# A change to a kernel

A Trainium2 kernel in raw Bass. Each change is traced through the code before it is run; then its result is given, and at the end why.

## The inputs

From the reference program:

~~~python
kernel_name = 'mk_lm_tower_d1_tok_ids256_r4_24edc1'
~~~

The reference program's inputs, by name, type and shape:

~~~text
x: int32 [64, 128]
fside_BS_t: float32 [64, 128]
L0_tok_weight: float32 [64, 256]
L0_attn_Wq: float32 [64, 512]
L0_attn_Wk: float32 [64, 512]
L0_attn_Wv: float32 [64, 512]
L0_attn_Wo: float32 [512, 64]
L0_ffn_router_w1: float32 [64, 32]
L0_ffn_router_b1: float32 [32]
L0_ffn_router_w2: float32 [32, 6]
L0_ffn_router_b2: float32 [6]
L0_ffn_expert_w1: float32 [6, 64, 64]
L0_ffn_expert_b1: float32 [6, 64]
L0_ffn_expert_w2: float32 [6, 64, 64]
L0_ffn_expert_b2: float32 [6, 64]
L0_ffn_expert_w3: float32 [6, 64, 64]
L0_ffn_expert_b3: float32 [6, 64]
~~~

## The kernel

This version passes the check below. Parts that the changes do not touch are left out, as marked.

~~~python
from contextlib import ExitStack
import concourse.bass as bass
from concourse import mybir
F32 = mybir.dt.float32
F32R = mybir.dt.float32r
BF16 = mybir.dt.bfloat16
I32 = mybir.dt.int32
ALU = mybir.AluOpType
ACT = mybir.ActivationFunctionType
AX = mybir.AxisListType
P = 128
D = 64
HEADS = 8
NV = 256
VK = NV // P
NB = 64
S = 128
E = 6
PAIRS = E // 2
EPS = 1e-5
SCALE = float(D) ** 0.5
CG = 8
NG = NV // CG
FB = 16
NF = D // FB
UG = 8
UNITS = NF * NG // UG
UPF = NG // UG
GS_RING, G2_RING, BD_RING = 3, 4, 3
UH = UG // 2
NC = 16
BH = NB // 2
HEAD_ORDER = (0, 2, 4, 6, 1, 3, 5, 7)
T_BANKS = (2, 3, 4, 0)
BANK_ORDER = (0, 2, 1, 3)
QT = 4
TB = 8
STEPS = NB // TB
TOK = TB * S
HT = TOK // 2
RT = 15
LAG = 2
RING = 4
H_RING = 5
C_ID, C_IOTA, C_MASK, C_SEL, C_BM, C_TIE, C_CA, C_CB, C_END = (
    0, 128, 130, 138, 138 + 192, 334, 370, 370 + NC, 370 + 2 * NC)
A_BITS, B_BITS = 0x33, 0xCC
def home(r, m):
    return 4 * (m // 2) + 2 * r + m % 2
def build(nc, x_flat, x_t, consts, tab, wk, wqt, wvt, wo, rw1, rb1, rw2, rb2,
          w1, b1, w2, b2, w3, b3, out):
    vo_dram = nc.dram_tensor("vo_scratch", (NV, HEADS, D), F32, kind="Internal").ap()
    gate_dram = nc.dram_tensor("gate_scratch", (RING, E, TOK), F32, kind="Internal").ap()
    ids_dram = nc.dram_tensor("ids_scratch", (1, NB * S), BF16, kind="Internal").ap()
    with ExitStack() as ctx:
        def sem(name):
            return ctx.enter_context(nc.semaphore(name))
        def sb(name, shape, dt=F32, where=ctx):
            return where.enter_context(nc.sbuf_tensor(name, shape, dt))
        PS = ctx.enter_context(nc.psum_tensor("PS", [P, 8, 512], F32))
        cst = sb("cst", [P, C_END])
        ident = cst[:, C_ID:C_ID + P]
        table = sb("table", [P, VK, D])
        xt_i = sb("xt_i", [P, NB], I32)
        Htab = sb("Htab", [P, VK, NB, D])
        Hmid, Hlo = sb("Hmid", [P, VK, NB, D], BF16), sb("Hlo", [P, VK, NB, D], BF16)
        rb1_s = sb("rb1_s", [P, 1])
        rb2_s = sb("rb2_s", [P, E])
        R1 = sb("R1", [P, D // 2])
        R2 = sb("R2", [P, 4 * E])
        W1s = sb("W1s", [P, E * D])
        b1_s, nb2_s = sb("b1_s", [P, 2, PAIRS]), sb("nb2_s", [P, PAIRS])
        W2s = sb("W2s", [P, PAIRS, 2, D])
        W3s = sb("W3s", [P, PAIRS, D])
        BB = sb("BB", [D, 2, D], F32R)
        mhalf = sb("mhalf", [P, TB])
        xb = [sb(f"xb{i}", [P, TOK], BF16) for i in range(2)]
        att = ExitStack()
        A = sb("A", [P, NG // 2, NV], F32, att)
        VOr = sb("VOr", [P, NG // 2, D], F32, att)
        BD = [sb(f"BD{i}", [P, UH, QT, FB], F32, att) for i in range(BD_RING)]
# ... lines 82 to 84 left out
        b3f = sb("b3f", [D, D], F32, att)
        b3hi, b3lo = sb("b3hi", [D, D], F32R, att), sb("b3lo", [D, D], F32, att)
        b3t = sb("b3t", [D, 2, D], F32, att)
        selb2 = sb("selb2", [P, PAIRS, D], F32, att)
        lnt = sb("lnt", [P, 6, VK], F32, att)
        nT = sb("nT", [P, NV], F32, att)
        cnt = sb("cnt", [P, VK, NB], F32, att)
        Gs = [sb(f"Gs{i}", [P, QT, 2 * NV], F32, att) for i in range(GS_RING)]
        O1 = [sb(f"O1{i}", [P, 512], F32, att) for i in range(2)]
        rem = sb("rem", [P, VK, NB, FB], F32, att)
        G2 = [sb(f"G2{i}", [P, FB, NV], F32, att) for i in range(2)]
        setup = ExitStack()
        xc0 = sb("xc0", [P, VK, D], F32, setup)
        sq0 = sb("sq0", [P, VK, D], F32, setup)
        nn0 = sb("nn0", [P, VK, 2, D], F32, setup)
        wk_s = sb("wk_s", [P, 4, P], F32, setup)
        wqt_s = sb("wqt_s", [P, 4, P], F32, setup)
        wvt_s = sb("wvt_s", [P, 4, D], F32, setup)
        wo_s = sb("wo_s", [P, HEADS, D], F32, setup)
        WVO = sb("WVO", [P, HEADS, D], F32, setup)
        VOs = sb("VOs", [P, VK, HEADS * D], F32, setup)
        kT = sb("kT", [P, 4, NV], F32, setup)
        TS = sb("TS", [P, NG, CG, HEADS], F32, setup)
        xa, xc_ = sb("xa", [P, NB], I32, setup), sb("xc_", [P, NB], I32, setup)
        OHa, OHb = sb("OHa", [P, NB, NC], BF16, setup), sb("OHb", [P, NB, NC], BF16, setup)
        cnt_l = sb("cnt_l", [D, NC, BH], F32, setup)
        setup.close()
        G2 += [sb(f"G2{i}", [P, FB, NV], F32, att) for i in range(2, G2_RING)]
        att.close()
        OH = [sb(f"OH{i}", [P, VK, TOK], BF16) for i in range(2)]
        rem_s = [sb(f"rem_s{i}", [P, VK, TB, FB]) for i in range(2)]
        H2 = [sb(f"H2{i}", [P, TB, D]) for i in range(H_RING)]
        xc = sb("xc", [P, TB, D])
        sq = sb("sq", [P, TB, D])
        nrm = sb("nrm", [P, TB // 2, 2, D])
        st = sb("st", [P, 4, TB])
        X2 = [sb(f"X2{i}", [P, HT]) for i in range(RING)]
        RH = sb("RH", [P, TOK // 4])
        lg = sb("lg", [P, TB, E])
        lead, beats = sb("lead", [P, TB, E, E]), sb("beats", [P, TB, E, E])
        rank = sb("rank", [P, TB, E])
        ex, second, g1, both = (sb(n, [P, TB, E]) for n in ("ex", "second", "g1", "both"))
        gate = sb("gate", [P, TB, E])
        rt = sb("rt", [P, 8, TB])
        GT = [sb(f"GT{i}", [TB * E, P]) for i in range(2)]
        WB = [sb(f"WB{i}", [P, PAIRS, TOK]) for i in range(RING)]
        GG = [sb(f"GG{i}", [D, HT]) for i in range(RING)]
        GP = sb("GP", [D, HT], F32R)
        H1 = [sb(f"H1{q}", [P, TOK]) for q in range(PAIRS)]
        H2g = [sb(f"H2g{q}", [P, TOK]) for q in range(PAIRS)]
        OT = sb("OT", [P, HT])
        Y = [sb(f"Y{i}", [P, TB, D]) for i in range(2)]
# ... lines 137 to 144 left out
        vo_st, vo_ld = [sem(f"vo_st{k}") for k in range(VK)], [sem(f"vo_ld{k}") for k in range(VK)]
        oh_ready, cnt_ps, cnt_sb, cnt_ld = sem("oh_ready"), sem("cnt_ps"), sem("cnt_sb"), sem("cnt_ld")
        lg_ps, a_ready = sem("lg_ps"), sem("a_ready")
        bias_ps, sel_dve, bias_dve = sem("bias_ps"), sem("sel_dve"), sem("bias_dve")
        bd_ready, g_ps, gs_act, gs_dve = (sem(n) for n in ("bd_ready", "g_ps", "gs_act", "gs_dve"))
        sent = [[sem(f"sent{i}{j}") for j in range(4)] for i in range(GS_RING)]
        o_ps, o_sb, ot_ps, h_tab = (sem(n) for n in ("o_ps", "o_sb", "ot_ps", "h_tab"))
        x_ld = [sem(f"x_ld{i}") for i in range(2)]
        oh_b, h_ps, h_sb = sem("oh_b"), sem("h_ps"), sem("h_sb")
        rem_ok, mid_ok, lo_ok, cut_dve, cut_pool = (sem(n) for n in ("rem_ok", "mid_ok", "lo_ok", "cut_dve", "cut_pool"))
        ln_dve, ln_act, ln_pool = sem("ln_dve"), sem("ln_act"), sem("ln_pool")
        x_ps, x_sb, rh_ps, rh_sb = (sem(n) for n in ("x_ps", "x_sb", "rh_ps", "rh_sb"))
        rl_ps, rt_dve, ex_act, gate_ready, gt_ps, gt_sb = (sem(n) for n in (
            "rl_ps", "rt_dve", "ex_act", "gate_ready", "gt_ps", "gt_sb"))
        gate_st = [sem(f"gate_st{i}") for i in range(2)]
        wb_ld = [[sem(f"wb_ld{i}{q}") for q in range(PAIRS)] for i in range(RING)]
        gg_ld = [sem(f"gg_ld{i}") for i in range(RING)]
        gg_zero, gp_hi, gp_ready = sem("gg_zero"), sem("gp_hi"), sem("gp_ready")
        l1_ps, h1_sb, l2_ps, h2_sb, l3_ps, ot_sb, y_ps, y_sb = (sem(n) for n in (
            "l1_ps", "h1_sb", "l2_ps", "h2_sb", "l3_ps", "ot_sb", "y_ps", "y_sb"))
        y_st = [sem(f"y_st{i}") for i in range(2)]
        B_G, B_LG, B_O, B_OT = 0, 4, 4, 6
        B_H, B_X, B_L1, B_L2, B_Y = 0, 1, 3, 5, 7
        def x_load(eng, i):
            eng.dma_start(xb[i % 2][:], ids_dram[:, i * TOK:(i + 1) * TOK].broadcast_to([P, TOK]))\
               .then_inc(x_ld[i % 2], 16)
        def send_unit(eng, n):
            half = n // 2
            if half == 2 and n % 2 == 0:
                eng.wait_ge(cnt_ld, 32)
            if half >= G2_RING and n % 2 == 0:
                eng.wait_ge(o_ps, 4 * ((half - G2_RING) // 2 + 1))
            for m in BANK_ORDER:
                eng.wait_ge(gs_dve if m >= 2 else gs_act, 2 * n + m % 2 + 1)
                first = home(n % 2, m)
                eng.dma_start(G2[half % G2_RING][first::8, :, :],
                              Gs[n % GS_RING][:, m, :]).then_inc(sent[n % GS_RING][m], 16)
        def bank_sent(eng, n, m):
            eng.wait_ge(sent[n % GS_RING][m], 16 * (n // GS_RING + 1))
        def part_of(tab, i):
            return tab[:, :, i * TB:(i + 1) * TB, :].rearrange("p k b f -> p k (b f)")
        def upper(ap):
            return ap.bitcast(BF16).rearrange("p k b (f two) -> p k b f two", two=2)[:, :, :, :, 1]
        def last_of(ap, i):
            return ap[:, :, i * TB:(i + 1) * TB, (NF - 1) * FB:]
        def two_banks(b):
            return PS[:, b:b + 2, :].rearrange("p b n -> p (b n)")
        def l2_bank(q):
            return B_X if q == 2 else B_L2
        def contraction_after(n):
            fg, r = divmod(n, UPF)
            if fg == 0 or r < 2:
                return ()
            m = 4 * (fg - 1) + 2 * (r - 2)
            return (m, m + 1)
        def o_bank(m):
            return B_O + m % 2 if m < 4 * NF - 2 else B_G + m % 2
        def over(ap, n):
            return ap.unsqueeze(2).broadcast_to([ap.shape[0], ap.shape[1], n])
        def head_pair(ap, b):
            h = HEAD_ORDER[2 * b]
            return ap[:, :, :, h:h + 3:2].rearrange("p g c h -> p h g c")
        block = ctx.enter_context(nc.Block())
        @block.sync
        def _(sp):
            sp.dma_start(table[:], tab.rearrange("(k p) d -> p k d", p=P)).then_inc(ld_tab, 16)
            sp.dma_start(cst[:], consts).then_inc(ld_c, 16)
            for u in range(2):
                sp.dma_start(wk_s[u * D:(u + 1) * D], wk.rearrange("d (q m) -> d q m", m=P)).then_inc(ld_k, 16)
# ... lines 214 to 229 left out
            sp.wait_ge(cnt_sb, 2)
            for u in range(2):
                sp.dma_start(cnt[:, :, u * BH:(u + 1) * BH],
                             cnt_l[32 * u:32 * u + NC].rearrange("a (n k) b -> a n k b", k=VK)).then_inc(cnt_ld, 16)
            sp.wait_ge(ids_st, 16)
            x_load(sp, 0)
            x_load(sp, 1)
            sp.wait_ge(oh_b, VK)
            x_load(sp, 2)
            sp.wait_ge(oh_b, VK * 2)
            x_load(sp, 3)
            for i in range(STEPS + LAG):
                if i < STEPS:
                    if i + 4 < STEPS:
                        sp.wait_ge(oh_b, VK * (i + 3))
                        x_load(sp, i + 4)
                    sp.wait_ge(gt_sb, i + 1)
                    if i >= RING:
                        for q in range(PAIRS):
                            sp.wait_ge(wb_ld[i % RING][q], 32 * (i // RING))
                        sp.wait_ge(gg_ld[i % RING], 128 * (i // RING))
                    sp.dma_start(gate_dram[i % RING].rearrange("e (t k) -> t e k", k=S),
                                 GT[i % 2][:]).then_inc(gate_st[i % 2], 16)
                    sp.wait_ge(gate_st[i % 2], 16 * (i // 2 + 1))
                    if i >= RING:
                        sp.wait_ge(h2_sb, PAIRS * (i - RING + 1))
                        sp.wait_ge(gp_ready, i - RING + 1)
                    for q in range(PAIRS):
                        for e in range(2):
# ... lines 259 to 269 left out
                if i >= LAG:
                    s = i - LAG
                    sp.wait_ge(y_sb, s + 1)
                    sp.dma_start(out[s * TB:(s + 1) * TB].rearrange("t p f -> p t f"),
                                 Y[s % 2][:]).then_inc(y_st[s % 2], 16)
            for i in range(2):
                sp.wait_ge(y_st[i], 16 * (STEPS // 2))
        @block.gpsimd
        def _(pool):
            pool.memset(mhalf[:], -0.5).then_inc(const_ready, 1)
            for u in range(2):
                pool.dma_start(W2s[u * D:(u + 1) * D].rearrange("h q e f -> h (q e) f"),
                               w2.rearrange("e h f -> h e f")).then_inc(ld_w2, 16)
            pool.wait_ge(ln0, 4)
            pool.tensor_scalar(lnt[:, 2, :], lnt[:, 1, :], 1.0 / D, EPS, ALU.mult, ALU.add).then_inc(ln0_pool, 1)
            pool.wait_ge(ln0_pool, 1)
            pool.wait_ge(const_ready, 1)
            pool.tensor_tensor(lnt[:, 3, :], lnt[:, 2, :], mhalf[:, 0:VK], ALU.pow).then_inc(ln0_pool, 1)
            for n in range(UNITS):
                send_unit(pool, n)
            pool.wait_ge(o_ps, NF * 4)
            pool.wait_ge(h_tab, NF * 4 * VK)
            for i in range(RING):
                pool.memset(GG[i][:], 0.0).then_inc(gg_zero, 1)
            def cut(i):
                pool.tensor_tensor(rem_s[1][:], last_of(Htab[:], i), last_of(upper(Htab[:]), i), ALU.subtract)\
                    .then_inc(cut_pool, 1)
                pool.wait_ge(cut_pool, 3 * i - 2)
                pool.tensor_copy(last_of(Hmid[:], i), rem_s[1][:]).then_inc(cut_pool, 1)
                pool.wait_ge(cut_pool, 3 * i - 1)
                pool.tensor_tensor(last_of(Hlo[:], i), rem_s[1][:], last_of(Hmid[:], i), ALU.subtract)\
                    .then_inc(cut_pool, 1)
            def normalise(i):
                pool.wait_ge(ln_dve, 4 * i + 3)
                pool.wait_ge(cut_pool, 3 * min(i + 1, STEPS - 1))
                if i - 2 >= LAG:
                    pool.wait_ge(gp_ready, i - 1 - LAG)
                pool.tensor_scalar(st[:, 2, :], st[:, 1, :], EPS, None, ALU.add).then_inc(ln_pool, 1)
                pool.wait_ge(ln_pool, 2 * i + 1)
                pool.tensor_tensor(st[:, 3, :], st[:, 2, :], mhalf[:], ALU.pow).then_inc(ln_pool, 1)
            pool.wait_ge(gg_zero, RING)
            cut(1)
            normalise(0)
            pool.wait_ge(ln_pool, 2)
            cut(2)
            for i in range(STEPS + LAG):
                s = i - LAG
                if i + 1 < STEPS:
                    normalise(i + 1)
                if s >= 0:
                    pool.wait_ge(gp_hi, s + 1)
                    if i + 1 < STEPS:
                        pool.wait_ge(ln_pool, 2 * (i + 2))
                    elif s >= 1:
                        pool.wait_ge(gp_ready, s)
                    pool.tensor_tensor(GP[32:D], GG[s % RING][32:D], GP[32:D].bitcast(F32), ALU.subtract)\
                        .then_inc(gp_ready, 1)
                if i + 3 < STEPS:
                    if s >= 0:
                        pool.wait_ge(gp_ready, s + 1)
                    else:
                        pool.wait_ge(ln_pool, 2 * (i + 2))
                    cut(i + 3)
        @block.scalar
        def _(act):
            act.dma_start(xt_i[:], x_t).then_inc(ld_x, 16)
            act.dma_start(ids_i[:], x_flat.rearrange("o (b s) -> (o b) s", s=S)).then_inc(ld_ids, 16)
            act.dma_start(wvt_s[:], wvt.rearrange("(q p) d -> p q d", p=P)).then_inc(ld_v, 16)
            act.dma_start(wo_s[:], wo.rearrange("p (h o) -> p h o", o=D)).then_inc(ld_o, 16)
            act.dma_start(b1_s[:], b1).then_inc(ld_b, 16)
            act.dma_start(b2_s[:], b2).then_inc(ld_b, 16)
            act.dma_start(b3_s[:], b3).then_inc(ld_b, 16)
            act.dma_start(W3s[:], w3.rearrange("(q p) o -> p q o", p=P)).then_inc(ld_w3, 16)
            act.wait_ge(nT_ps, 1)
            act.activation(nT[:], PS[:, 6, 0:NV], ACT.Copy).then_inc(nT_sb, 1)
            act.wait_ge(wvo_ps, 1)
            for odd in range(2):
                act.activation(WVO[:, odd::2, :], PS[:, 5 + 2 * odd, 0:4 * D].rearrange("p (h o) -> p h o", o=D),
                               ACT.Copy).then_inc(wvo_sb, 1)
            for k in range(VK):
                act.wait_ge(vo_ps, k + 1)
                act.activation(VOs[:, k, :], PS[:, 6 + k, :], ACT.Copy).then_inc(vo_sb, 1)
            for b, n in ((0, 1), (1, 3)):
                act.wait_ge(t_ps, n)
# ... lines 354 to 360 left out
            def o_evac(m):
                act.wait_ge(o_ps, m + 1)
                if m >= 2:
                    act.wait_ge(ot_ps, m - 1)
                act.activation(O1[m % 2][:], PS[:, o_bank(m), :], ACT.Relu).then_inc(o_sb, 1)
            def middle(q, k):
                act.wait_ge(rem_ok, VK * q + k + 1)
                act.activation(Hmid[:, k, :, q * FB:(q + 1) * FB], rem[:, k], ACT.Copy).then_inc(mid_ok, 1)
            for n in range(UNITS):
                for j in (0, 1):
                    if n >= GS_RING:
                        bank_sent(act, n - GS_RING, j)
                    act.wait_ge(g_ps, QT * n + BANK_ORDER.index(j) + 1)
                    act.activation(Gs[n % GS_RING][:, j, :], PS[:, B_G + j, :], ACT.Copy).then_inc(gs_act, 1)
                if n % UPF in (1, 2) and n > 2 * UPF:
                    middle(n // UPF - 2, n % UPF - 1)
# ... lines 377 to 382 left out
            def relu1(s, q):
                act.wait_ge(l1_ps, PAIRS * s + q + 1)
                if s >= 1:
                    act.wait_ge(l2_ps, PAIRS * (s - 1) + q + 1)
                for u in range(2):
                    ins = act.activation(H1[q][:, u * HT:(u + 1) * HT], PS[:, B_L1 + u, :], ACT.Relu,
                                         bias=b1_s[:, u, q:q + 1])
                ins.then_inc(h1_sb, 1)
            def take_h(i):
                act.wait_ge(h_ps, i + 1)
                if i >= H_RING:
                    act.wait_ge(y_sb, i - H_RING + 1)
                act.activation(H2[i % H_RING][:].rearrange("p t f -> p (t f)"), PS[:, B_H, :], ACT.Copy)\
                   .then_inc(h_sb, 1)
            def gates_hi(s):
                act.wait_ge(gg_ld[s % RING], 128 * (s // RING + 1))
                if s >= 1:
                    act.wait_ge(l3_ps, s)
                act.activation(GP[:], GG[s % RING][:], ACT.Copy).then_inc(gp_hi, 1)
            def squares(i):
                act.wait_ge(ln_dve, 4 * i + 2)
                act.activation(sq[:], xc[:], ACT.Square, scale=1.0 / SCALE).then_inc(ln_act, 1)
            def rows_out(i):
                act.wait_ge(x_ps, i + 1)
                if i >= RING:
                    act.wait_ge(l1_ps, PAIRS * (i - RING + 1))
                act.activation(X2[i % RING][:], PS[:, B_X, :], ACT.Copy).then_inc(x_sb, 1)
            act.wait_ge(ld_b, 48)
            act.wait_ge(ld_r, 64)
# ... lines 412 to 415 left out
            for i in range(STEPS + LAG):
# ... lines 417 to 428 left out
                    act.wait_ge(rt_dve, RT * i + 4)
                    act.activation(ex[:], ex[:], ACT.Exp).then_inc(ex_act, 1)
                if b:
                    relu1(s, 2)
                if a:
                    act.wait_ge(rt_dve, RT * i + 11)
                    act.activation(rt[:, 5, :], rt[:, 4, :], ACT.Exp).then_inc(ex_act, 1)
                if 0 <= s + 1 < STEPS:
                    relu1(s + 1, 0)
                if i + 2 < STEPS:
                    take_h(i + 2)
                if ahead:
                    rows_out(i + 1)
                if b:
                    act.wait_ge(l3_ps, s + 1)
                    act.activation(OT[:], PS[:, B_Y, :], ACT.Copy).then_inc(ot_sb, 1)
                if a:
                    act.wait_ge(gt_ps, i + 1)
                    if i >= 2:
                        act.wait_ge(gate_st[i % 2], 16 * (i // 2))
                    act.activation(GT[i % 2][:], PS[0:TB * E, B_L2, 0:P], ACT.Copy).then_inc(gt_sb, 1)
        @block.tensor
        def _(pe):
# ... lines 452 to 502 left out
            def counts():
                pe.wait_ge(oh_ready, 2)
                pe.wait_ge(a_ready, 3)
                for b in range(BH):
                    for u in range(2):
                        ins = pe.matmul(PS[32 * u:32 * u + NC, 5, b * NC:(b + 1) * NC], OHa[:, u * BH + b, :],
                                        OHb[:, u * BH + b, :], start=True, stop=True)
                ins.then_inc(cnt_ps, 1)
            def bias():
                pe.wait_ge(sel_dve, 1)
                pe.wait_ge(ld_w3, 16)
                pe.wait_ge(a_ready, 4)
                for q in range(PAIRS):
                    ins = pe.matmul(PS[0:D, 6, 0:D], selb2[:, q, :], W3s[:, q, :], start=(q == 0), stop=(q == 2))
                ins.then_inc(bias_ps, 1)
            def unit(n):
# ... lines 519 to 522 left out
                for w in range(2):
                    for x in range(UH):
                        for i in BANK_ORDER:
                            if n >= 1 and w == 0 and x == 0:
                                pe.wait_ge(gs_dve if i >= 2 else gs_act, 2 * (n - 1) + i % 2 + 1)
                            rows = slice(32 * i, 32 * i + 32)
                            ins = pe.matmul(PS[32 * x:32 * x + 32, B_G + i, w * NV:(w + 1) * NV],
# ... lines 530 to 555 left out
            def turn(m):
                pe.wait_ge(o_sb, m + 1)
                if m >= 2:
                    pe.wait_ge(h_tab, VK * (m - 1))
                for x in range(4):
                    ins = pe.transpose(PS[:, B_OT + m % 2, x * P:(x + 1) * P], O1[m % 2][:, x * P:(x + 1) * P], ident)
                ins.then_inc(ot_ps, 1)
# ... lines 563 to 581 left out
            def gather(i):
                pe.wait_ge(oh_b, VK * (i + 1))
                if i == 0:
                    pe.wait_ge(lo_ok, VK * (NF - 1))
                    pe.wait_ge(h_tab, NF * 4 * VK)
                    pe.wait_ge(cut_dve, 3)
                else:
                    pe.wait_ge(cut_pool, 3 * i)
                if i >= 1:
                    pe.wait_ge(h_sb, i)
                high = upper(Htab[:])[:, :, i * TB:(i + 1) * TB].rearrange("p k b f -> p k (b f)")
                parts = (high, part_of(Hmid, i), part_of(Hlo, i))
                for t in range(TB):
                    for k in range(VK):
                        for x, part in enumerate(parts):
                            ins = pe.matmul(PS[:, B_H, t * D:(t + 1) * D], OH[i % 2][:, k, t * S:(t + 1) * S],
                                            part[:, k, t * D:(t + 1) * D], start=(k == 0 and x == 0),
                                            stop=(k == 1 and x == 2))
                ins.then_inc(h_ps, 1)
            def turn_rows(i):
                pe.wait_ge(ln_dve, 4 * i + 4)
                if i > LAG:
                    pe.wait_ge(h2_sb, PAIRS * (i - LAG))
                for j in range(TB // 2):
                    ins = pe.transpose(PS[:, B_X, j * P:(j + 1) * P], nrm[:, j].rearrange("p u d -> p (u d)"), ident)
                ins.then_inc(x_ps, 1)
            def hidden(i):
                pe.wait_ge(x_sb, i + 1)
                if i == 0:
                    pe.wait_ge(ld_r, 64)
                if i >= 1:
                    pe.wait_ge(rh_sb, i)
                for j in range(4):
                    rows = slice(j // 2 * D, j // 2 * D + D)
                    ins = pe.matmul(PS[32 * j:32 * j + 32, B_X + 1, 0:TOK // 4], R1[rows, :],
                                    X2[i % RING][rows, j % 2 * (HT // 2):(j % 2 + 1) * (HT // 2)],
                                    start=True, stop=True, skip_group_check=True)
                ins.then_inc(rh_ps, 1)
            def router(i):
                pe.wait_ge(rh_sb, i + 1)
                if i > LAG:
                    pe.wait_ge(y_sb, i - LAG)
                elif i >= 1:
                    pe.wait_ge(rt_dve, RT * (i - 1) + 1)
                for c in range(2):
                    ins = pe.matmul(PS[:, B_Y, c * 4 * E:(c + 1) * 4 * E], RH[:, c * P:(c + 1) * P], R2[:],
                                    start=True, stop=True)
                ins.then_inc(rl_ps, 1)
            def turn_gates(i):
                pe.wait_ge(gate_ready, i + 1)
                if i >= 1:
                    pe.wait_ge(gt_sb, i)
                if i >= LAG:
                    pe.wait_ge(h2_sb, PAIRS * (i - LAG + 1))
                pe.transpose(PS[0:TB * E, B_L2, 0:P], gate[:].rearrange("p t e -> p (t e)"), ident)\
                  .then_inc(gt_ps, 1)
            def layer1(s, q):
                if PAIRS * s + q >= 1:
                    pe.wait_ge(h1_sb, PAIRS * s + q)
                if s == 0 and q == 0:
                    pe.wait_ge(ld_w1, 16)
                for u in range(2):
                    rows = slice(u * D, (u + 1) * D)
                    ins = pe.matmul(PS[:, B_L1 + u, :], W1s[rows, q * P:(q + 1) * P], X2[s % RING][rows, :],
                                    start=True, stop=True)
                ins.then_inc(l1_ps, 1)
            def layer2(s, q):
                pe.wait_ge(h1_sb, PAIRS * s + q + 1)
                if s == 0 and q == 0:
                    pe.wait_ge(ld_w2, 32)
                if q == 0:
                    pe.wait_ge(gt_sb, min(s + LAG, STEPS))
                if q == 2:
                    pe.wait_ge(rh_sb, min(s + LAG + 1, STEPS))
                elif PAIRS * s + q >= 1:
                    pe.wait_ge(h2_sb, PAIRS * s + q)
                for u, e in ((0, 0), (0, 1), (1, 1), (1, 0)):
                    rows = slice((u ^ e) * D, (u ^ e) * D + D)
                    ins = pe.matmul(PS[e * D:(e + 1) * D, l2_bank(q) + u, :], W2s[rows, q, e, :],
                                    H1[q][rows, u * HT:(u + 1) * HT], start=True, stop=True, skip_group_check=True)
                ins.then_inc(l2_ps, 1)
            def layer3(s, q):
                pe.wait_ge(h2_sb, PAIRS * s + q + 1)
                if q == 0:
                    if s >= 1:
                        pe.wait_ge(y_sb, s)
                    if s + LAG < STEPS:
                        pe.wait_ge(rt_dve, RT * (s + LAG) + 1)
                for u in range(2):
                    ins = pe.matmul(PS[u * D:(u + 1) * D, B_Y, :], W3s[:, q, :], H2g[q][:, u * HT:(u + 1) * HT],
                                    start=(q == 0), stop=False, skip_group_check=True)
                if q == PAIRS - 1:
                    pe.wait_ge(gp_ready, s + 1)
                    ins = pe.matmul(PS[:, B_Y, :], BB[:].rearrange("p u o -> p (u o)"), GP[:], start=False, stop=True,
                                    skip_group_check=True)
                    ins.then_inc(l3_ps, 1)
            def turn_out(s):
                pe.wait_ge(ot_sb, s + 1)
                for j in range(4):
                    ins = pe.transpose(PS[:, B_Y, j * P:(j + 1) * P], OT[:, j * P:(j + 1) * P], ident)
                ins.then_inc(y_ps, 1)
            gather(0)
            gather(1)
            turn_rows(0)
            hidden(0)
            for i in range(STEPS + LAG):
                a, b, s, ahead = i < STEPS, i >= LAG, i - LAG, i + 1 < STEPS
                if b:
                    layer1(s, 1)
                    layer2(s, 0)
                if a:
                    router(i)
                if i + 2 < STEPS:
                    gather(i + 2)
                if b:
                    layer1(s, 2)
                    layer2(s, 1)
                    layer3(s, 0)
                    layer2(s, 2)
                if 0 <= s + 1 < STEPS:
                    layer1(s + 1, 0)
                if b:
# ... lines 704 to 715 left out
        def _(dve):
            dve.wait_ge(ld_tab, 16)
            dve.tensor_reduce(lnt[:, 0, :], table[:], AX.X, ALU.add).then_inc(ln0, 1)
            dve.wait_ge(ln0, 1)
            dve.scalar_tensor_tensor(out=xc0[:], in0=lnt[:, 0, :].unsqueeze(2).broadcast_to([P, VK, D]),
                                     scalar=-1.0 / D, in1=table[:], op0=ALU.mult, op1=ALU.add).then_inc(ln0, 1)
            dve.wait_ge(ln0, 2)
            dve.tensor_tensor(sq0[:], xc0[:], xc0[:], ALU.mult).then_inc(ln0, 1)
            dve.wait_ge(ln0, 3)
            dve.tensor_reduce(lnt[:, 1, :], sq0[:], AX.X, ALU.add).then_inc(ln0, 1)
            dve.wait_ge(ld_c, 16)
            dve.wait_ge(ld_x, 16)
            dve.tensor_scalar(xa[:], xt_i[:], A_BITS, None, ALU.bitwise_and).then_inc(x_bits, 1)
            dve.tensor_scalar(xc_[:], xt_i[:], B_BITS, None, ALU.bitwise_and).then_inc(x_bits, 1)
            for n, (oh, bits, at) in enumerate(((OHa, xa, C_CA), (OHb, xc_, C_CB))):
                dve.wait_ge(x_bits, n + 1)
                dve.tensor_tensor(oh[:], bits[:].unsqueeze(2).broadcast_to([P, NB, NC]),
                                  cst[:, at:at + NC].unsqueeze(1).broadcast_to([P, NB, NC]), ALU.is_equal)\
                   .then_inc(oh_ready, 1)
            dve.wait_ge(ld_ids, 16)
            dve.tensor_copy(ids_b[:], ids_i[:]).then_inc(ids_ok, 1)
            dve.wait_ge(ln0_pool, 2)
            for u in range(2):
                dve.tensor_tensor(nn0[:, :, u, :], xc0[:], lnt[:, 3, :].unsqueeze(2).broadcast_to([P, VK, D]),
                                  ALU.mult).then_inc(ln0, 1)
            dve.wait_ge(ld_b, 48)
            for q in range(PAIRS):
                ins = dve.tensor_scalar(selb2[:, q, :], cst[:, C_SEL + q * D:C_SEL + (q + 1) * D], b2_s[:, q:q + 1],
                                        None, ALU.mult)
            ins.then_inc(sel_dve, 1)
            dve.tensor_scalar(nb2_s[:], b2_s[:], -1.0, None, ALU.mult).then_inc(sel_dve, 1)
            for b in range(2):
                dve.wait_ge(k_ps, b + 1)
                dve.tensor_copy(kT[:, b::2, :], PS[:, b, :].rearrange("p (q c) -> p q c", c=NV)).then_inc(k_sb, 1)
            for b, n in ((2, 2), (3, 4)):
                dve.wait_ge(t_ps, n)
                dve.tensor_copy(head_pair(TS[:], b),
                                PS[:, T_BANKS[b], :].rearrange("p (h g c) -> p h g c", h=2, c=CG)).then_inc(t_dve, 1)
            def bd(n):
                fg, r = divmod(n, UPF)
                if fg == 0 and r % 2 == 0:
                    dve.wait_ge(vo_ld[r // 2], 32)
                if n >= BD_RING:
                    dve.wait_ge(g_ps, QT * (n - BD_RING + 1))
                vo = VOr[:, r * UH:(r + 1) * UH, fg * FB:(fg + 1) * FB]
                dve.tensor_tensor(BD[n % BD_RING][:], vo.unsqueeze(2).broadcast_to([P, UH, QT, FB]),
                                  cst[:, C_MASK:C_MASK + QT].unsqueeze(1).unsqueeze(3).broadcast_to([P, UH, QT, FB]),
                                  ALU.mult).then_inc(bd_ready, 1)
            def counts_out():
                dve.wait_ge(cnt_ps, 1)
                for u in range(2):
                    dve.tensor_copy(cnt_l[32 * u:32 * u + NC],
                                    PS[32 * u:32 * u + NC, 5, :].rearrange("a (b n) -> a n b", n=NC)).then_inc(cnt_sb, 1)
            def table_rows(m):
                fg, j = divmod(m, 4)
                dve.wait_ge(ot_ps, m + 1)
                for k in range(VK):
                    o = Htab[:, k].rearrange("p b (f2 u f) -> p f2 u f b", u=2, f=FB // 2)[:, fg, :, 2 * j:2 * j + 2, :]
                    e = table[:, k].rearrange("p (f2 u f) -> p f2 u f", u=2, f=FB // 2)[:, fg, :, 2 * j:2 * j + 2]
                    src = PS[:, B_OT + m % 2, :].rearrange("p (f k u b) -> p k u f b", k=VK, u=2, b=NB)[:, k]
                    dve.tensor_tensor(o, src, e.unsqueeze(3).broadcast_to([P, 2, 2, NB]), ALU.add).then_inc(h_tab, 1)
            def mixture_weights(n):
                if n == 0:
                    dve.wait_ge(bias_ps, 1)
                    dve.tensor_tensor(b3f[:], PS[0:D, 6, 0:D], b3_s[:], ALU.add).then_inc(bias_dve, 1)
                    dve.wait_ge(bias_dve, 1)
                    dve.tensor_copy(b3hi[:], b3f[:]).then_inc(bias_dve, 1)
                if n == 1:
                    dve.wait_ge(bias_dve, 2)
                    dve.tensor_tensor(b3lo[:], b3f[:], b3hi[:].bitcast(F32), ALU.subtract).then_inc(bias_dve, 1)
                    for u in range(2):
                        dve.tensor_scalar(b3t[:, u, :], b3hi[:].bitcast(F32), cst[0:D, C_BM + u:C_BM + u + 1], None,
                                          ALU.mult).then_inc(bias_dve, 1)
                if n == 2:
                    dve.wait_ge(bias_dve, 5)
                    for u in range(2):
                        dve.scalar_tensor_tensor(out=BB[:, u, :], in0=b3lo[:],
                                                 scalar=cst[0:D, C_BM + 2 + u:C_BM + 3 + u], in1=b3t[:, u, :],
                                                 op0=ALU.mult, op1=ALU.add).then_inc(bias_dve, 1)
            def remainder(q, k):
                f = slice(q * FB, (q + 1) * FB)
                dve.wait_ge(h_tab, VK * 4 * (q + 1))
                if q >= 1:
                    dve.wait_ge(lo_ok, VK * (q - 1) + k + 1)
                dve.tensor_tensor(rem[:, k], Htab[:, k, :, f], upper(Htab[:])[:, k, :, f], ALU.subtract)\
                   .then_inc(rem_ok, 1)
            def low(q, k):
                f = slice(q * FB, (q + 1) * FB)
                dve.wait_ge(mid_ok, VK * q + k + 1)
                dve.tensor_tensor(Hlo[:, k, :, f], rem[:, k], Hmid[:, k, :, f], ALU.subtract).then_inc(lo_ok, 1)
            bd(0)
            bd(1)
            for n in range(UNITS):
                for j in (2, 3):
# ... lines 810 to 825 left out
                for m in contraction_after(n):
                    if m % 4:
                        table_rows(m - 1)
            def one_hot_ids(i):
                dve.wait_ge(x_ld[i % 2], 16 * (i // 2 + 1))
                if i >= 2:
                    dve.wait_ge(h_ps, i - 1)
                for k in range(VK):
                    dve.tensor_scalar(OH[i % 2][:, k, :], xb[i % 2][:], cst[:, C_IOTA + k:C_IOTA + k + 1], None,
                                      ALU.is_equal).then_inc(oh_b, 1)
            table_rows(4 * (NF - 1) - 1)
            for k in range(VK):
# ... lines 838 to 842 left out
            for m in range(4 * (NF - 1), 4 * NF):
                table_rows(m)
            def cut():
                dve.wait_ge(h_tab, NF * 4 * VK)
                dve.tensor_tensor(rem_s[0][:], last_of(Htab[:], 0), last_of(upper(Htab[:]), 0), ALU.subtract)\
                   .then_inc(cut_dve, 1)
                dve.wait_ge(cut_dve, 1)
                dve.tensor_copy(last_of(Hmid[:], 0), rem_s[0][:]).then_inc(cut_dve, 1)
                dve.wait_ge(cut_dve, 2)
                dve.tensor_tensor(last_of(Hlo[:], 0), rem_s[0][:], last_of(Hmid[:], 0), ALU.subtract)\
                   .then_inc(cut_dve, 1)
            def centre(i):
                dve.wait_ge(h_sb, i + 1)
                dve.tensor_reduce(st[:, 0, :], H2[i % H_RING][:], AX.X, ALU.add).then_inc(ln_dve, 1)
                dve.wait_ge(ln_dve, 4 * i + 1)
                dve.scalar_tensor_tensor(out=xc[:], in0=over(st[:, 0, :], D), scalar=-1.0 / D,
                                         in1=H2[i % H_RING][:], op0=ALU.mult, op1=ALU.add).then_inc(ln_dve, 1)
            def variance(i):
                dve.wait_ge(ln_act, i + 1)
                dve.tensor_reduce(st[:, 1, :], sq[:], AX.X, ALU.add).then_inc(ln_dve, 1)
            def normalise(i):
                dve.wait_ge(ln_pool, 2 * i + 2)
                if i >= 1:
                    dve.wait_ge(x_ps, i)
                dve.tensor_tensor(nrm[:].rearrange("p j u d -> p u j d"), xc[:].rearrange("p (u j) d -> p u j d", u=2),
                                  over(st[:, 3, :], D).rearrange("p (u j) d -> p u j d", u=2), ALU.mult)\
                   .then_inc(ln_dve, 1)
            def gate2(s, q):
                dve.wait_ge(l2_ps, PAIRS * s + q + 1)
                dve.wait_ge(wb_ld[s % RING][q], 32 * (s // RING + 1))
                if s >= 1 and q == 0:
                    dve.wait_ge(l3_ps, s)
                dve.scalar_tensor_tensor(out=H2g[q][:], in0=two_banks(l2_bank(q)), scalar=nb2_s[:, q:q + 1],
                                         in1=WB[s % RING][:, q, :], op0=ALU.max, op1=ALU.mult).then_inc(h2_sb, 1)
            def count_it(ins):
                ins.then_inc(rt_dve, 1)
            def then(ins, n):
                ins.then_inc(rt_dve, 1)
                dve.wait_ge(rt_dve, n)
# ... lines 882 to 896 left out
            def two_best(i):
                n = RT * i
                dve.wait_ge(ex_act, 2 * i + 1)
                dve.wait_ge(rt_dve, n + 6)
                count_it(dve.scalar_tensor_tensor(out=second[:], in0=rank[:], scalar=1.0, in1=ex[:],
                                                  op0=ALU.is_equal, op1=ALU.mult))
                then(dve.tensor_reduce(rt[:, 1, :], ex[:], AX.X, ALU.add), n + 8)
                count_it(dve.tensor_reduce(rt[:, 3, :], second[:], AX.X, ALU.add))
                then(dve.reciprocal(rt[:, 2, :], rt[:, 1, :]), n + 10)
                count_it(dve.scalar_tensor_tensor(out=rt[:, 4, :], in0=rt[:, 3, :], scalar=-1.0, in1=rt[:, 2, :],
                                                  op0=ALU.add, op1=ALU.mult))
            def gates(i):
                n = RT * i
                dve.wait_ge(ex_act, 2 * i + 2)
                count_it(dve.scalar_tensor_tensor(out=g1[:], in0=rank[:], scalar=1.0, in1=over(rt[:, 5, :], E),
                                                  op0=ALU.is_equal, op1=ALU.mult))
                then(dve.tensor_scalar(rt[:, 6, :], rt[:, 5, :], 1.0, None, ALU.add), n + 13)
                count_it(dve.reciprocal(rt[:, 7, :], rt[:, 6, :]))
                then(dve.scalar_tensor_tensor(out=both[:], in0=rank[:], scalar=0.0, in1=g1[:],
                                              op0=ALU.is_equal, op1=ALU.add), n + 15)
                if i >= 1:
                    dve.wait_ge(gt_ps, i)
                dve.tensor_tensor(gate[:], both[:], over(rt[:, 7, :], E), ALU.mult).then_inc(gate_ready, 1)
            def result(s):
                dve.wait_ge(y_ps, s + 1)
                if s >= 2:
                    dve.wait_ge(y_st[s % 2], 16 * (s // 2))
                dve.tensor_tensor(Y[s % 2][:].rearrange("p (u j) o -> p u j o", u=2),
                                  PS[:, B_Y, :].rearrange("p (j u o) -> p u j o", u=2, o=D),
                                  H2[s % H_RING][:].rearrange("p (u j) o -> p u j o", u=2), ALU.add).then_inc(y_sb, 1)
            cut()
            dve.wait_ge(sel_dve, 2)
            centre(0)
            variance(0)
            normalise(0)
            one_hot_ids(2)
            centre(1)
            for i in range(STEPS + LAG):
                a, b, s, ahead = i < STEPS, i >= LAG, i - LAG, i + 1 < STEPS
# ... lines 936 to 946 left out
                    two_best(i)
                if b:
                    gate2(s, 2)
                else:
                    normalise(i + 1)
                if a:
                    gates(i)
                if i + 2 < STEPS:
                    centre(i + 2)
                if i + 3 < STEPS:
                    one_hot_ids(i + 3)
                if b:
                    result(s)
_NAMES = ("x_flat", "x_t", "consts", "tab", "wk", "wqt", "wvt", "wo", "rw1", "rb1", "rw2", "rb2",
          "w1", "b1", "w2", "b2", "w3", "b3")
def shape_constants():
    import numpy as np
    c = np.zeros((P, C_END), np.float32)
    p = np.arange(P)
    c[:, C_ID:C_ID + P] = np.eye(P)
# ... lines 967 to 970 left out
        for u in range(2):
            for z in range(2):
                for e in range(E):
                    row = 32 * w + 12 * u + 6 * z + e
                    c[(e % 2) * D:(e % 2 + 1) * D, C_SEL + (e // 2) * D + row] = 1
                    c[row, C_BM + 2 * z + u] = 1
    for e in range(E):
        for f in range(E):
            c[:, C_TIE + e * E + f] = 0.0 if f < e else 1.2e-38 if f > e else 3e38
    for k in range(VK):
        for r in range(2):
            for m in range(QT):
                for i in range(4 * QT):
                    at, token = home(r, m) + 8 * i, k * P + (r * UG + 2 * (i // QT) + m // 2) * CG + m % 2 * QT + i % QT
                    c[:, C_CA + at // 8] = token & A_BITS
                    c[:, C_CB + at % 8 * VK + k] = token & B_BITS
    return c
def kernel(x, fside_BS_t, L0_tok_weight, L0_attn_Wq, L0_attn_Wk, L0_attn_Wv, L0_attn_Wo,
           L0_ffn_router_w1, L0_ffn_router_b1, L0_ffn_router_w2, L0_ffn_router_b2,
# ... lines 990 to 1008 left out
    arrays = {
# ... lines 1010 to 1017 left out
        "rw1": np.tile(np.asarray(L0_ffn_router_w1), (2, 1)),
        "rb1": np.tile(np.asarray(L0_ffn_router_b1), 4).reshape(P, 1),
# ... lines 1020 to 1030 left out
    for name in _NAMES:
        arrays[name] = np.ascontiguousarray(arrays[name])
        args.append(nc.dram_tensor(name, arrays[name].shape, mybir.dt.from_np(arrays[name].dtype),
                                   kind="ExternalInput").ap())
    out = nc.dram_tensor("h_out", (NB, S, D), F32, kind="ExternalOutput").ap()
# ... lines 1036 to 1039 left out
~~~

## The check

Each version is built for the chip and then run in the instruction-level simulator with its race detector on. The run must end, and the outputs must be finite and agree with the reference within bounds. A version can fail by a data race, a semaphore race, a deadlock, NaN or inf, wrong values, a read of memory that it has not written, or a refusal by the build. The simulator fills memory that was never written with NaN and refuses most reads of bytes that still belong to an earlier tile.

## Change 1, to the kernel above

~~~diff
--- before.py
+++ after.py
@@ -5,6 +5,7 @@
 F32R = mybir.dt.float32r
 BF16 = mybir.dt.bfloat16
 I32 = mybir.dt.int32
+U32 = mybir.dt.uint32
 ALU = mybir.AluOpType
 ACT = mybir.ActivationFunctionType
 AX = mybir.AxisListType
@@ -41,9 +42,10 @@
 RT = 15
 LAG = 2
 RING = 4
-H_RING = 5
-C_ID, C_IOTA, C_MASK, C_SEL, C_BM, C_TIE, C_CA, C_CB, C_END = (
-    0, 128, 130, 138, 138 + 192, 334, 370, 370 + NC, 370 + 2 * NC)
+ON_PE = 3
+NBP = ON_PE * TB
+C_ID, C_IOTA, C_MASK, C_SEL, C_BM, C_TIE, C_CA, C_CB, C_ROW, C_END = (
+    0, 128, 130, 138, 138 + 192, 334, 370, 370 + NC, 370 + 2 * NC, 370 + 2 * NC + NB)
 A_BITS, B_BITS = 0x33, 0xCC
 def home(r, m):
     return 4 * (m // 2) + 2 * r + m % 2
@@ -51,6 +53,7 @@
           w1, b1, w2, b2, w3, b3, out):
     vo_dram = nc.dram_tensor("vo_scratch", (NV, HEADS, D), F32, kind="Internal").ap()
     gate_dram = nc.dram_tensor("gate_scratch", (RING, E, TOK), F32, kind="Internal").ap()
+    h_dram = nc.dram_tensor("h_scratch", (NV * NB, D), F32, kind="Internal").ap()
     ids_dram = nc.dram_tensor("ids_scratch", (1, NB * S), BF16, kind="Internal").ap()
     with ExitStack() as ctx:
         def sem(name):
@@ -63,7 +66,8 @@
         table = sb("table", [P, VK, D])
         xt_i = sb("xt_i", [P, NB], I32)
         Htab = sb("Htab", [P, VK, NB, D])
-        Hmid, Hlo = sb("Hmid", [P, VK, NB, D], BF16), sb("Hlo", [P, VK, NB, D], BF16)
+        Hmid, Hlo = sb("Hmid", [P, VK, NBP, D], BF16), sb("Hlo", [P, VK, NBP, D], BF16)
+        row_of = sb("row_of", [P, NB], U32)
         rb1_s = sb("rb1_s", [P, 1])
         rb2_s = sb("rb2_s", [P, E])
         R1 = sb("R1", [P, D // 2])
@@ -91,7 +95,7 @@
         cnt = sb("cnt", [P, VK, NB], F32, att)
         Gs = [sb(f"Gs{i}", [P, QT, 2 * NV], F32, att) for i in range(GS_RING)]
         O1 = [sb(f"O1{i}", [P, 512], F32, att) for i in range(2)]
-        rem = sb("rem", [P, VK, NB, FB], F32, att)
+        rem = sb("rem", [P, VK, NBP, FB], F32, att)
         G2 = [sb(f"G2{i}", [P, FB, NV], F32, att) for i in range(2)]
         setup = ExitStack()
         xc0 = sb("xc0", [P, VK, D], F32, setup)
@@ -113,7 +117,7 @@
         att.close()
         OH = [sb(f"OH{i}", [P, VK, TOK], BF16) for i in range(2)]
         rem_s = [sb(f"rem_s{i}", [P, VK, TB, FB]) for i in range(2)]
-        H2 = [sb(f"H2{i}", [P, TB, D]) for i in range(H_RING)]
+        H2 = [sb(f"H2{i}", [P, TB, D]) for i in range(STEPS)]
         xc = sb("xc", [P, TB, D])
         sq = sb("sq", [P, TB, D])
         nrm = sb("nrm", [P, TB // 2, 2, D])
@@ -151,6 +155,8 @@
         o_ps, o_sb, ot_ps, h_tab = (sem(n) for n in ("o_ps", "o_sb", "ot_ps", "h_tab"))
         x_ld = [sem(f"x_ld{i}") for i in range(2)]
         oh_b, h_ps, h_sb = sem("oh_b"), sem("h_ps"), sem("h_sb")
+        rows_ok, h_st = sem("rows_ok"), sem("h_st")
+        h_ld = {i: sem(f"h_ld{i}") for i in range(ON_PE, STEPS)}
         rem_ok, mid_ok, lo_ok, cut_dve, cut_pool = (sem(n) for n in ("rem_ok", "mid_ok", "lo_ok", "cut_dve", "cut_pool"))
         ln_dve, ln_act, ln_pool = sem("ln_dve"), sem("ln_act"), sem("ln_pool")
         x_ps, x_sb, rh_ps, rh_sb = (sem(n) for n in ("x_ps", "x_sb", "rh_ps", "rh_sb"))
@@ -236,13 +242,12 @@
             x_load(sp, 1)
             sp.wait_ge(oh_b, VK)
             x_load(sp, 2)
-            sp.wait_ge(oh_b, VK * 2)
-            x_load(sp, 3)
+            sp.wait_ge(h_tab, NF * 4 * VK)
+            for k in range(VK):
+                sp.dma_start(h_dram[k * P * NB:(k + 1) * P * NB].rearrange("(p b) f -> p (b f)", b=NB)[:, NBP * D:],
+                             Htab[:, k, NBP:, :].rearrange("p b f -> p (b f)")).then_inc(h_st, 16)
             for i in range(STEPS + LAG):
                 if i < STEPS:
-                    if i + 4 < STEPS:
-                        sp.wait_ge(oh_b, VK * (i + 3))
-                        x_load(sp, i + 4)
                     sp.wait_ge(gt_sb, i + 1)
                     if i >= RING:
                         for q in range(PAIRS):
@@ -301,12 +306,20 @@
                     .then_inc(cut_pool, 1)
             def normalise(i):
                 pool.wait_ge(ln_dve, 4 * i + 3)
-                pool.wait_ge(cut_pool, 3 * min(i + 1, STEPS - 1))
+                pool.wait_ge(cut_pool, 3 * min(i + 1, ON_PE - 1))
                 if i - 2 >= LAG:
                     pool.wait_ge(gp_ready, i - 1 - LAG)
                 pool.tensor_scalar(st[:, 2, :], st[:, 1, :], EPS, None, ALU.add).then_inc(ln_pool, 1)
                 pool.wait_ge(ln_pool, 2 * i + 1)
                 pool.tensor_tensor(st[:, 3, :], st[:, 2, :], mhalf[:], ALU.pow).then_inc(ln_pool, 1)
+            def fetch(i):
+                if i == ON_PE:
+                    pool.wait_ge(rows_ok, 1)
+                    pool.wait_ge(h_st, 16 * VK)
+                for t in range(TB):
+                    pool.indirect_dma_start(H2[i][:, t, :], None, h_dram,
+                                            bass.IndirectOffsetOnAxis(row_of[:, i * TB + t:i * TB + t + 1], 0))\
+                        .then_inc(h_ld[i], 16)
             pool.wait_ge(gg_zero, RING)
             cut(1)
             normalise(0)
@@ -324,12 +337,8 @@
                         pool.wait_ge(gp_ready, s)
                     pool.tensor_tensor(GP[32:D], GG[s % RING][32:D], GP[32:D].bitcast(F32), ALU.subtract)\
                         .then_inc(gp_ready, 1)
-                if i + 3 < STEPS:
-                    if s >= 0:
-                        pool.wait_ge(gp_ready, s + 1)
-                    else:
-                        pool.wait_ge(ln_pool, 2 * (i + 2))
-                    cut(i + 3)
+                if ON_PE <= i + 3 < STEPS:
+                    fetch(i + 3)
         @block.scalar
         def _(act):
             act.dma_start(xt_i[:], x_t).then_inc(ld_x, 16)
@@ -390,9 +399,7 @@
                 ins.then_inc(h1_sb, 1)
             def take_h(i):
                 act.wait_ge(h_ps, i + 1)
-                if i >= H_RING:
-                    act.wait_ge(y_sb, i - H_RING + 1)
-                act.activation(H2[i % H_RING][:].rearrange("p t f -> p (t f)"), PS[:, B_H, :], ACT.Copy)\
+                act.activation(H2[i][:].rearrange("p t f -> p (t f)"), PS[:, B_H, :], ACT.Copy)\
                    .then_inc(h_sb, 1)
             def gates_hi(s):
                 act.wait_ge(gg_ld[s % RING], 128 * (s // RING + 1))
@@ -435,7 +442,7 @@
                     act.activation(rt[:, 5, :], rt[:, 4, :], ACT.Exp).then_inc(ex_act, 1)
                 if 0 <= s + 1 < STEPS:
                     relu1(s + 1, 0)
-                if i + 2 < STEPS:
+                if i + 2 < ON_PE:
                     take_h(i + 2)
                 if ahead:
                     rows_out(i + 1)
@@ -691,7 +698,7 @@
                     layer2(s, 0)
                 if a:
                     router(i)
-                if i + 2 < STEPS:
+                if i + 2 < ON_PE:
                     gather(i + 2)
                 if b:
                     layer1(s, 2)
@@ -732,6 +739,8 @@
                 dve.tensor_tensor(oh[:], bits[:].unsqueeze(2).broadcast_to([P, NB, NC]),
                                   cst[:, at:at + NC].unsqueeze(1).broadcast_to([P, NB, NC]), ALU.is_equal)\
                    .then_inc(oh_ready, 1)
+            dve.scalar_tensor_tensor(out=row_of[:], in0=xt_i[:], scalar=float(NB), in1=cst[:, C_ROW:C_ROW + NB],
+                                     op0=ALU.mult, op1=ALU.add).then_inc(rows_ok, 1)
             dve.wait_ge(ld_ids, 16)
             dve.tensor_copy(ids_b[:], ids_i[:]).then_inc(ids_ok, 1)
             dve.wait_ge(ln0_pool, 2)
@@ -797,7 +806,7 @@
                 dve.wait_ge(h_tab, VK * 4 * (q + 1))
                 if q >= 1:
                     dve.wait_ge(lo_ok, VK * (q - 1) + k + 1)
-                dve.tensor_tensor(rem[:, k], Htab[:, k, :, f], upper(Htab[:])[:, k, :, f], ALU.subtract)\
+                dve.tensor_tensor(rem[:, k], Htab[:, k, :NBP, f], upper(Htab[:])[:, k, :NBP, f], ALU.subtract)\
                    .then_inc(rem_ok, 1)
             def low(q, k):
                 f = slice(q * FB, (q + 1) * FB)
@@ -852,11 +861,14 @@
                 dve.tensor_tensor(last_of(Hlo[:], 0), rem_s[0][:], last_of(Hmid[:], 0), ALU.subtract)\
                    .then_inc(cut_dve, 1)
             def centre(i):
-                dve.wait_ge(h_sb, i + 1)
-                dve.tensor_reduce(st[:, 0, :], H2[i % H_RING][:], AX.X, ALU.add).then_inc(ln_dve, 1)
+                if i < ON_PE:
+                    dve.wait_ge(h_sb, i + 1)
+                else:
+                    dve.wait_ge(h_ld[i], 16 * TB)
+                dve.tensor_reduce(st[:, 0, :], H2[i][:], AX.X, ALU.add).then_inc(ln_dve, 1)
                 dve.wait_ge(ln_dve, 4 * i + 1)
                 dve.scalar_tensor_tensor(out=xc[:], in0=over(st[:, 0, :], D), scalar=-1.0 / D,
-                                         in1=H2[i % H_RING][:], op0=ALU.mult, op1=ALU.add).then_inc(ln_dve, 1)
+                                         in1=H2[i][:], op0=ALU.mult, op1=ALU.add).then_inc(ln_dve, 1)
             def variance(i):
                 dve.wait_ge(ln_act, i + 1)
                 dve.tensor_reduce(st[:, 1, :], sq[:], AX.X, ALU.add).then_inc(ln_dve, 1)
@@ -923,7 +935,7 @@
                     dve.wait_ge(y_st[s % 2], 16 * (s // 2))
                 dve.tensor_tensor(Y[s % 2][:].rearrange("p (u j) o -> p u j o", u=2),
                                   PS[:, B_Y, :].rearrange("p (j u o) -> p u j o", u=2, o=D),
-                                  H2[s % H_RING][:].rearrange("p (u j) o -> p u j o", u=2), ALU.add).then_inc(y_sb, 1)
+                                  H2[s][:].rearrange("p (u j) o -> p u j o", u=2), ALU.add).then_inc(y_sb, 1)
             cut()
             dve.wait_ge(sel_dve, 2)
             centre(0)
@@ -953,8 +965,6 @@
                     gates(i)
                 if i + 2 < STEPS:
                     centre(i + 2)
-                if i + 3 < STEPS:
-                    one_hot_ids(i + 3)
                 if b:
                     result(s)
 _NAMES = ("x_flat", "x_t", "consts", "tab", "wk", "wqt", "wvt", "wo", "rw1", "rb1", "rw2", "rb2",
@@ -977,6 +987,7 @@
     for e in range(E):
         for f in range(E):
             c[:, C_TIE + e * E + f] = 0.0 if f < e else 1.2e-38 if f > e else 3e38
+    c[:, C_ROW:C_ROW + NB] = np.arange(NB)
     for k in range(VK):
         for r in range(2):
             for m in range(QT):
~~~

### Trace

1. The hunks, in order.
- `U32` is added. `H_RING` goes; `ON_PE = 3`, `NBP = 24` and `C_ROW` (402) come, and `C_END` becomes 466.
- `h_dram`, 16384 rows of 64 F32, is added.
- `Hmid`, `Hlo` and `rem` shrink from 64 to 24 batches; `row_of` [128, 64] U32 is added.
- `H2` grows from 5 tiles to 8, with no ring.
- Semaphores `rows_ok`, `h_st` and `h_ld[3..7]` are added.
- SP drops `x_load` 3..7 and stores Htab batches 24..63.
- Pool cuts only steps 1 and 2; `fetch` gathers steps 3..7.
- ACT `take_h`, PE `gather` and DVE `one_hot_ids` stop at step 2.
- DVE makes `row_of`; `remainder`, `centre` and `result` change indices or waits.
- `C_ROW` is filled with 0..63.

2. Is the row number right? `row_of` = `xt_i` * 64 + `cst[:, C_ROW + b]`, so token*64 + b. The store slices `h_dram[k*8192:(k+1)*8192]`, viewed as `(p b) f`, so token k*128+p at batch b lies in row (k*128+p)*64 + b. These agree. The old matmul summed one-hot rows against `Htab[:, k, i*TB+t]`, with output partition equal to position s. `row_of[:, i*TB+t]` selects the same batch, and partition s holds that position's token. The largest value is 255*64+63 = 16383, the last row, and exact in VectorE's fp32.

3. Are the operands of the `row_of` instruction loaded? `dve.wait_ge(ld_c, 16)` and `dve.wait_ge(ld_x, 16)` stand above it on the same queue. The inputs are int32 and fp32 in SBUF and the output is uint32 in SBUF; the Trainium skill says VectorE converts integer operands and computes in fp32. Both inputs start at partition 0. It closes.

4. Are all gathered rows written? The store covers `[:, NBP * D:]`, columns 1536..4095, matched by `Htab[:, k, NBP:, :]`, 40*64 = 2560 elements. Batches 24..63 are stored. `fetch(3)` begins at batch 24 and `fetch(7)` ends at 63, so no row of batches 0..23 is addressed, although the source operand names all of `h_dram`.

5. Are store and gather ordered? SP waits `h_tab` >= NF*4*VK = 32, which is every table add: 16 values of m, 2 increments each. No printed line writes Htab later; `cut` only reads it. Two stores give `h_st` 32, and Pool's first fetch waits `16 * VK` = 32, the full total, with `rows_ok` 1. The later fetches follow in Pool's queue. Each step has its own `h_ld[i]`: 8 gathers of 16, and `centre` waits `16 * TB` = 128. Partial counts therefore cannot satisfy it, as the skill's warning on shared DMA semaphores requires.

6. Do the gathers land on live attention memory? After `att.close()`, OH takes 8 KiB and rem_s 2 KiB, so H2 runs from 10 to 26 KiB. That overlaps A, VOr, BD and the small bias and id buffers. Before any fetch, Pool waits `o_ps` 16 and `h_tab` 32. The contractions are over, and the BD and A reads precede them on PE. The id buffers' DMA into `ids_dram` is behind SP's `ids_st` wait, which precedes `h_st`. No overlap remains live from the printed lines.

7. The later tiles shift up 6 KiB while `rem` shrinks by 2*40*16*4 = 5 KiB and moves G2 down. Which writer is early? The GG memset is the only shifted one. GG sits near 94 KiB, within about 90 to 106 of `G2[2]`. The memset follows `pool.wait_ge(o_ps, NF * 4)`, so every G2 reader has finished. OH and rem_s keep their offsets. xc, sq, nrm and X2 are written only after `h_sb` 1, which needs `gather(0)` and its `h_tab` and `lo_ok` waits. WB loads follow `gt_sb`. The relative place of setup and `G2[2]` is unchanged. Space falls: Hmid and Hlo save 20 KiB together, and H2 adds 6.

8. The three-step PE path. `gather(0)` waits `cut_dve` 3, `gather(1)` `cut_pool` 3, and `gather(2)` `cut_pool` 6; `cut(1)` and `cut(2)` give 6. Pool `normalise(i)` waits `3 * min(i + 1, 2)`: 3, then 6 for ever. `last_of` and `part_of` reach batch 23, inside NBP. `rem[:, k]` and `Hmid[:, k, :, ...]` are both 24 batches. `x_load(2)` reuses `xb[0]` after `oh_b` 2, and `one_hot_ids(2)` waits `x_ld[0]` 32, which loads 0 and 2 supply. `h_ps` and `h_sb` stop at 3; `centre` waits `h_sb` only for i < 3.

9. Can the new loop lock? DVE at i=1 runs `centre(3)` and needs `fetch(3)`. Pool issues it at its i=0, after `normalise(1)`, which needs `ln_dve` 7, from work before `centre(3)`. At a middle trip, DVE i=4 runs `centre(6)`, fetched in Pool's i=3 after `normalise(4)` and the gate subtraction for s=1. These need DVE's fourth `variance` and ACT's `gates_hi(1)`, both earlier work. The last fetch, 7, is at Pool i=4, and `centre(7)` is at DVE i=5. SP's `h_tab` wait needs nothing SP issues later: load 2 is already issued. The left-out parts of the ACT and DVE loops hold the exact places of `variance` and `gates_hi`; nothing printed makes a cycle.

10. Which waits went with the removed blocks? Pool lost `gp_ready` >= s+1 before cut, but `normalise(i+2)` in the next trip waits `gp_ready` i+1-LAG, the same s+1. The `ln_pool` wait before cut guarded Pool's next work; `normalise(2)` instead waits `ln_dve` 11, after DVE's `normalise(1)` has waited `ln_pool` 4, so `st` is safe. At the tail `gp_ready, s` remains. ACT lost the `y_sb` wait, which protected only H2's ring; each H2 tile is now written once. OT is still guarded, because `layer3` waits `y_sb` s before `l3_ps`. PE lost `h_sb`, which guarded only bank 0, not written by anything else in the loop. `turn_rows`, `layer2` and `router` keep their own waits.

11. Is the gather legal? It is on Pool, whose SWDGE the Trainium skill names for indirect DMA. The offset operand is [128, 1] and the output [128, 64] contiguous in SBUF. Destinations are separate per t; repeated source rows are harmless, the warning on duplicates being for scatter. 128 rows of 256 B per call is modest; the skill gives no exact ring count to sum against.

12. Weighing. No fault was found. The riskiest access is the indirect read of `h_dram` into `H2[3]`: its source is closed by `pool.wait_ge(h_st, 16 * VK)` and its consumer by `dve.wait_ge(h_ld[i], 16 * TB)`. Doubt remains in unprinted loop lines and in how the indirect source operand, partly unwritten, is treated. The forecast is a pass.

Verdict before the run: it passes the check (chance of passing: 82 in 100).

### Result

The version failed with a data race.

~~~text
RaceCondition: Serialization hazard (Pool instruction with Q7 core 2 reading SBUF partitions 32-47 then Pool instruction with Q7 core 0 reading SBUF partitions 32-47): the earlier instruction completes at semaphore $171 >= 128 and engine Pool has only waited for $171 >= 0 when the current instruction issues; two Q7 cores both reading, or both writing, the same 16 SBUF partitions at the same time can corrupt data and hang the Pool engine (seen on trn2 hardware). Make the Pool engine wait for the earlier instruction's completion before it issues the current one.
Earlier instruction:
I-489 :  PL DMACopy out=[dt.float32@H24_set+448:[[512, 128], [1, 64]]] in=[dt.float32@h_scratch_set:[[64, 16384], [1, 64]], dt.uint32@row_of_set+39:[[64, 128], [1, 1]], R[Pool_last_index_487]] queue=qPoolDynamic mode=Copy oob_is_err=True cce_op=AluOpType.bypass single_packet=False ant_dge_precooked=False  update:S[h_ld4]+=16
Current instruction:
I-497 :  PL TensorTensor wait:S[ln_pool]>=8 out=[dt.float32r@GP_set+16384:[[512, 32], [1, 512]]] in=[dt.float32@GG0_set+16384:[[512, 32], [1, 512]], dt.float32@GP_set+16384:[[512, 32], [1, 512]]] op=AluOpType.subtract  update:S[gp_ready]++1
~~~

## Trying a fix

The earlier instruction is the last gather of `fetch(4)`: offset column 39 is 4*8+7, and `h_ld4` reaches 128 after eight gathers. It starts at partition 0, so core 2 reads partitions 32-47 of `row_of`. The current one, at Pool's trip i=2, is the `GP[32:D]` subtraction; cores count from its start partition, so core 0 reads 32-47. Only DVE waits `h_ld[4]`, later. The change's `fetch(i + 3)` set this off. Pool must wait for every issued gather before that subtraction. Waiting there, not in `fetch`, leaves the gathers a trip. The reverse pair is open too: the change removed `gp_ready` >= s+1, so `fetch(5)` to `fetch(7)` can meet an unfinished subtraction. That wait returns before `fetch`; the one in `normalise` comes too late.

~~~diff
--- before.py
+++ after.py
@@ -332,4 +332,6 @@
                 if s >= 0:
                     pool.wait_ge(gp_hi, s + 1)
+                    for j in range(ON_PE, min(i + 3, STEPS)):
+                        pool.wait_ge(h_ld[j], 16 * TB)
                     if i + 1 < STEPS:
                         pool.wait_ge(ln_pool, 2 * (i + 2))
@@ -339,4 +341,6 @@
                         .then_inc(gp_ready, 1)
                 if ON_PE <= i + 3 < STEPS:
+                    if s >= 0:
+                        pool.wait_ge(gp_ready, s + 1)
                     fetch(i + 3)
         @block.scalar
~~~

At trip i the gathers issued so far are those of steps 3 to min(i+2, 7), exactly the loop's range, and each semaphore totals 128. The gathers need nothing later from Pool, so no new cycle arises. Each later fetch now follows a finished subtraction. Other Pool instructions in the loop start at partition 0 and keep their core mapping. No space changes. A second fault in left-out lines, or in the gather's source, remains possible; a pass is likely. Chance of passing: 86 in 100.

The patched version passed the check.

The run confirms that the two orders together suffice; it tested neither hunk alone, and the patched version was not run on a chip. The patch cures the fault. "Pool must wait for every issued gather" is too broad: while i + 1 < STEPS, `normalise(i + 1)` covers the steps up to i+1, so `h_ld[i + 2]` would do while i + 2 < STEPS, and in the trips after that no gather is left to wait for. Gathers no longer overlap the subtractions; the same wait could stand in `normalise`.

## Why change 1 failed

Two Q7 cores must not both read, or both write, the same 16 partitions at once: that rule is the message's. Here the two reads are of different tensors. The Trainium skill's GPSIMD page adds that consecutive Pool instructions are no barrier between cores. Before the change, the growing `cut_pool` wait and `gp_ready` >= s+1 kept the two orders. A chip could be harmed too: the hazard is real on trn2, with corruption or a Pool hang possible.

The trace in hindsight. Step 10 went wrong. It let the removed `gp_ready` >= s+1 go because "`normalise(i+2)` in the next trip waits `gp_ready` i+1-LAG, the same s+1". That wait comes after the fetch; the removed one stood before the Pool work that followed the subtraction. Its list of lost waits also omits the growing `cut_pool` wait; step 8 saw it stop at 6 and did not ask what it had completed.

Steps 5 and 11 traced the gather's DRAM source, its consumer and its legality. They never set its `row_of` read beside Pool's own next instructions.

The printed code showed the gap. In the passing kernel, `cut_pool, 3 * min(i + 1, STEPS - 1)`, then the `ln_pool` wait, completed each cut and normalise before the subtraction. The change puts no `h_ld` wait on Pool in its place.

Step 9 also miscounts: `normalise(4)` waits `ln_dve` 19, the fifth `variance`, not the fourth. That does not alter its conclusion.

To carry over. When indirect gathers replace compute on the Pool queue, check each Pool instruction that can still overlap a gather and whose operand starts at another partition. Where two different cores would then both read, or both write, the same 16 partitions, a wait or an explicit drain on Pool must cover the earlier one's completion, in both orders.
